# A change to a kernel

A Trainium2 kernel in raw Bass. Each change is traced through the code before it is run; then its result is given, and at the end why.

## The inputs

From the reference program:

~~~python
kernel_name = 'mk_perceiver_d1_seqx_r8_81eca4'
~~~

The reference program's inputs, by name, type and shape:

~~~text
x: float32 [1, 64, 128]
ctx_768: float32 [1, 6272, 96]
L0_xattn_Wq: float32 [128, 1024]
L0_xattn_Wk: float32 [96, 1024]
L0_xattn_Wv: float32 [96, 1024]
L0_xattn_Wout: float32 [1024, 128]
L0_xattn_bout: float32 [128]
L0_attn_Wq: float32 [128, 128]
L0_attn_Wk: float32 [128, 128]
L0_attn_Wv: float32 [128, 128]
L0_attn_Wo: float32 [128, 128]
L0_attn_qn_w: float32 [8]
L0_attn_kn_w: float32 [8]
L0_ffn_Wg: float32 [128, 8]
L0_ffn_W1: float32 [8, 128, 512]
L0_ffn_b1: float32 [8, 512]
L0_ffn_W2: float32 [8, 512, 128]
L0_ffn_b2: float32 [8, 128]
L0_ffn_Ws1: float32 [128, 512]
L0_ffn_bs1: float32 [512]
L0_ffn_Ws2: float32 [512, 128]
L0_ffn_bs2: float32 [128]
~~~

## The kernel

This version passes the check below. Parts that the changes do not touch are left out, as marked.

~~~python
from contextlib import ExitStack
import concourse.bass as bass
from concourse import mybir
F32 = mybir.dt.float32
F32R = mybir.dt.float32r
BF16 = mybir.dt.bfloat16
U32 = mybir.dt.uint32
ALU = mybir.AluOpType
ACT = mybir.ActivationFunctionType
AX = mybir.AxisListType
TOK, DM = 64, 128
KEYS, CD = 6272, 96
XH, XD = 8, 128
Q = XH * TOK
QB = Q // 128
TILE = 128
TPC = 7
CHUNK = TPC * TILE
NCH = KEYS // CHUNK
SPANS = [(0,)] + [(c, c + 1) for c in range(1, NCH, 2)]
NSP = len(SPANS)
R32, RHI, RLO = 3, 4, 3
HALF = CHUNK // 2
XSCALE = 1.5 * XD ** -0.5
SH, SD = 16, 8
NE, FF = 8, 512
FC = FF // 128
EPB = 2
# ... lines 29 to 39 stand in the diff
            return ctx.enter_context(nc.sbuf_tensor(name, shape, dt))
        def pb(name, shape, dt=F32):
            return ctx.enter_context(nc.psum_tensor(name, shape, dt))
        def sem(name):
            return ctx.enter_context(nc.semaphore(name))
        x_sb = sb("x_sb", [TOK, DM])
        xb = sb("xb", [2 * TOK, DM])
        warm = sb("warm", [128, 512], BF16)
        bout_b = sb("bout_b", [TOK, DM])
# ... lines 49 to 56 stand in the diff
        Bm = sb("Bm", [CD + 1, XH, DM + 1])
        ctx32 = [sb(f"ctx32_{p}", [CD, CHUNK]) for p in range(R32)]
        ctx_hi = [sb(f"ctx_hi_{p}", [CD + 1, CHUNK], F32R) for p in range(RHI)]
        ctx_lo = [sb(f"ctx_lo_{p}", [CD, CHUNK], F32R) for p in range(RLO)]
        val32 = [sb(f"val32_{p}", [128, TPC, CD + 1]) for p in range(2)]
        val_hi = [sb(f"val_hi_{p}", [128, TPC, CD + 1], F32R) for p in range(2)]
        val_lo = [sb(f"val_lo_{p}", [128, TPC, CD + 1], F32R) for p in range(2)]
        q_hi = [sb(f"q_hi_{p}", [CD + 1, Q], F32R) for p in range(2)]
        q_lo = sb("q_lo", [CD, Q], F32R)
        mx = [sb(f"mx_{p}", [128, QB]) for p in range(2)]
        m_run = [sb(f"m_run_{p}", [128, QB], F32R) for p in range(2)]
# ... lines 68 to 79 left out
        xnT = sb("xnT", [DM, 2 * TOK])
        xr = [sb(f"xr_{i}", [2 * TOK, DM]) for i in range(4)]
        x1 = sb("x1", [TOK, DM])
        rs_x = sb("rs_x", [2 * TOK, XH // 2])
# ... lines 84 to 93 left out
        qm = sb("qm", [128, 2, TOK])
        km = sb("km", [128, 8, TOK])
        vm = sb("vm", [128, 8, 17])
        smax = sb("smax", [128, 8])
        sd = sb("sd", [128, 8, TOK])
        pe_ = sb("pe_", [128, 8, TOK])
        pT = sb("pT", [128, 4, 128])
        rsum = sb("rsum", [128, 8])
        ao = sb("ao", [128, 8, 8])
# ... lines 103 to 109 stand in the diff
        sel_sb = sb("sel_sb", [8, 8 * TOK])
        halves = sb("halves", [TOK, 128])
        nlm = sb("nlm", [TOK, 1])
        le = sb("le", [TOK, NE])
        ls = sb("ls", [TOK, 1])
        lr = sb("lr", [TOK, 1])
        pr = sb("pr", [TOK, NE])
# ... lines 117 to 119 left out
        wsum = sb("wsum", [TOK, 1])
        wr = sb("wr", [TOK, 1])
        w2v = sb("w2v", [TOK, 2])
        c1 = sb("c1", [TOK, NE])
        c2 = sb("c2", [TOK, NE])
        cw = sb("cw", [TOK, NE + 1])
        cwd = sb("cwd", [TOK, NE, TOK])
# ... lines 127 to 135 stand in the diff
        PO = pb("PO", [128, 2, 512])
# ... lines 137 to 147 stand in the diff
        s_cv = [sem(f"val_{p}_loaded") for p in range(2)]
        s_ones = sem("constants_set")
        s_dz = sem("vector_constants_set")
        s_idr = sem("ident_rounded")
        s_ve = sem("variance_ready")
        s_pow = sem("inverse_root_ready")
        s_xn = sem("normed_ready")
        s_xnT_ps = sem("normed_transposed")
        s_xnT = sem("normed_T_ready")
# ... lines 157 to 175 left out
        s_ex = sem("probs_ready")
# ... lines 177 to 188 left out
        s_x1 = sem("x1_copied")
# ... lines 190 to 196 left out
        s_km = sem("k_masked")
        s_vm = sem("v_masked")
        s_ss = sem("self_scores_ready")
        s_sd = sem("self_scores_shifted")
        s_sp = sem("self_probs_ready")
        s_pt = sem("self_probs_transposed")
        s_ptc = sem("self_probs_T_ready")
# ... lines 204 to 219 left out
        s_th = sem("tanh_ready")
        s_hs = sem("silu_ready")
# ... lines 222 to 225 left out
        ident = cst[:, C_ID:C_ID + 128]
        block = ctx.enter_context(nc.Block())
        max_blocks, broadcast_after = {}, {}
        for s, span in enumerate(SPANS[:-1]):
            after = SPANS[s + 1]
            todo = [(c, b) for c in after for b in range(QB)]
            slots = [(span[0], t) for t in (0, 1, 2, 3, 3, 4, 5, 5)] if len(span) == 1 else \
                [(span[0], t) for t in (1, 2, 3, 4)] + [(span[1], t) for t in (0, 1, 2, 3)]
# ... lines 234 to 245 stand in the diff
            sp.dma_start(wo_x[:, :, :], wout).then_inc(s_wv, 16)
            sp.dma_start(val32[0][:, :, 0:CD], ctx_n[0]).then_inc(s_cv[0], 16)
            sp.dma_start(ctx32[1][:, :], ctx_t[:, 1, :]).then_inc(s_ct[1], 16)
            sp.dma_start(ctx32[2][:, :], ctx_t[:, 2, :]).then_inc(s_ct[2], 16)
            sp.dma_start(val32[1][:, :, 0:CD], ctx_n[1]).then_inc(s_cv[1], 16)
            sp.dma_start(wqkv_sb[:, :], wqkv).then_inc(s_aw, 16)
            sp.dma_start(woT_sb[:, :, :], wo_t).then_inc(s_aw, 16)
            sp.dma_start(nw[:, :], norm_w).then_inc(s_aw, 16)
            sp.dma_start(wg_sb[:, :], wg).then_inc(s_fb, 16)
            sp.dma_start(b1_sb[:, 0:NB, :], b1_rows).then_inc(s_fb, 16)
            sp.dma_start(b1_sb[0:FC, NB, :], bs1_rows).then_inc(s_fb, 16)
            sp.dma_start(b2_sb[:, :], b2_rows).then_inc(s_fb, 16)
            sp.dma_start(sel_sb[:, :], sel8).then_inc(s_fb, 16)
            sp.dma_start(w2_sb[:, NE, :, :], ws2).then_inc(s_fw2, 16)
            def load_ctx(c):
                sp.wait_ge(s_hi, c - R32 + 1)
                sp.wait_ge(s_lo, c - R32 + 1)
                sp.dma_start(ctx32[c % R32][:, :], ctx_t[:, c, :]).then_inc(s_ct[c % R32], 16)
            def load_val(c):
# ... lines 265 to 279 stand in the diff
        @block.gpsimd
        def _(pool):
            fills = [(expo[:, :], -0.5), (Bm[:, :, :], 0.0), (Bm[CD:CD + 1, :, DM:DM + 1], 1.0), (halves[:, :], 0.5),
# ... lines 283 to 294 stand in the diff
                    pool.wait_ge(s_sc, TPC * (c - RLO + 1))
                pool.tensor_tensor(ctx_lo[c % RLO][:, :], ctx32[c % R32][:, :],
                                   ctx_hi[c % RHI][0:CD, :].bitcast(F32), ALU.subtract).then_inc(s_lo, 1)
            def low_values(c):
                pool.wait_ge(s_vh, c + 1)
                if c >= 2:
                    pool.wait_ge(s_pv, TPC * (c - 1))
                pool.tensor_tensor(val_lo[c % 2][:, :, :], val32[c % 2][:, :, :],
                                   val_hi[c % 2][:, :, :].bitcast(F32), ALU.subtract).then_inc(s_vl, 1)
            def max_change(s):
                pool.wait_ge(s_mb, s + 1)
                if s == 0:
                    pool.wait_ge(s_dz, 3)
                if s >= 1:
# ... lines 309 to 333 stand in the diff
                    act.wait_ge(s_pv, TPC * (c - 1))
                act.activation(val_hi[c % 2][:, :, :], val32[c % 2][:, :, :], ACT.Copy).then_inc(s_vh, 1)
            for j in range(2):
                act.wait_ge(s_A_ps, j + 1)
                act.activation(A[:, 4 * j:4 * j + 4, :], PS[:, j, 0:4 * CD].rearrange("p (h c) -> p h c", h=4),
                               ACT.Copy, scale=XSCALE).then_inc(s_A, 1)
            act.wait_ge(s_q_ps, 1)
            act.activation(q_hi[0][0:CD, :], PO[0:CD, 0, :], ACT.Copy).then_inc(s_qh, 1)
            act.wait_ge(s_qh, 1)
            act.activation(q_hi[1][0:CD, :], q_hi[0][0:CD, :].bitcast(F32), ACT.Copy).then_inc(s_qh, 1)
            act.wait_ge(s_ones, 6 + RHI + 2)
            high_values(0)
            for j in range(2):
                act.wait_ge(s_B_ps, j + 1)
                act.activation(Bm[0:CD, 4 * j:4 * j + 4, 0:DM], PS[0:CD, j, :].rearrange("p (h c) -> p h c", h=4),
                               ACT.Copy).then_inc(s_B, 1)
            def max_rows(s):
                act.wait_ge(s_bc, s + 1)
                if s >= 2:
                    act.wait_ge(s_sc, tiles_before[s - 1])
# ... lines 354 to 359 stand in the diff
                for t in range(TPC):
                    n = TPC * c + t
                    act.wait_ge(s_sc, n + 1)
                    if n >= 3:
                        act.wait_ge(s_pv, n - 2)
                    act.activation(p_hi[n % 3][:, :], PS[:, n % 2, :], ACT.Exp).then_inc(s_eh, 1)
# ... lines 366 to 380 stand in the diff
            act.wait_ge(s_qkv, 1)
            act.activation(sq[:, :], PO[0:TOK, 0, 0:2 * DM], ACT.Square).then_inc(s_sq, 1)
# ... lines 383 to 390 stand in the diff
            for n, b in enumerate([NB] + list(range(NB))):
# ... lines 392 to 398 stand in the diff
            def link(ins):
                steps[0] += 1
                ins.then_inc(s_dve, 1)
                dve.wait_ge(s_dve, steps[0])
            def layer_norm(n, src, copies):
                link(dve.bn_stats(st[:, :], src))
                link(dve.bn_aggr(mv[:, :], st[:, :]))
                dve.tensor_scalar(ve[:, :], mv[:, 1:2], LN_EPS, None, ALU.add).then_inc(s_ve, 1)
                dve.wait_ge(s_pow, n)
                dve.tensor_scalar(xn[:, :], src, mv[:, 0:1], rstd[:, 0:1], ALU.subtract,
                                  ALU.mult).then_inc(s_xn, 1)
                dve.wait_ge(s_xnT_ps, n)
                if copies == 2:
                    dve.tensor_copy(xnT[:, :].rearrange("p (a t) -> p a t", a=2),
# ... lines 413 to 418 stand in the diff
            dve.memset(acc[:, :], 0.0).then_inc(s_dz, 1)
            dve.memset(xb[TOK:2 * TOK, :], 0.0).then_inc(s_dz, 1)
            dve.wait_ge(s_x, 16)
            layer_norm(1, x_sb[:, :], 1)
            def high_part(c):
                dve.wait_ge(s_ct[c % R32], 16 * (c // R32 + 1))
                if c >= RHI:
                    dve.wait_ge(s_sc, TPC * (c - RHI + 1))
                dve.tensor_copy(ctx_hi[c % RHI][0:CD, :], ctx32[c % R32][:, :]).then_inc(s_hi, 1)
            def reduce_block(c, b):
                dve.wait_ge(s_mm, QB * c + b + 1)
                if b == 0 and c >= 2:
                    dve.wait_ge(s_mc, c - 1)
                dve.tensor_reduce(mx[c % 2][:, b:b + 1], PM[:, b % 2, :, 0:HALF], AX.XY, ALU.max).then_inc(s_mr, 1)
            def running_max(c):
                dve.wait_ge(s_mr, QB * (c + 1))
                if c >= 1:
                    dve.wait_ge(s_mc, c)
                if c >= 2:
                    dve.wait_ge(s_bc, sum(span[-1] <= c - 2 for span in SPANS))
                dve.tensor_tensor(m_run[c % 2][:, :], mx[c % 2][:, :], m_run[1 - c % 2][:, :].bitcast(F32),
                                  ALU.max).then_inc(s_mc, 1)
            def low_probs(n):
                dve.wait_ge(s_ex, n + 1)
                if n >= 3:
# ... lines 444 to 449 stand in the diff
                    dve.wait_ge(s_cb, s)
                dve.tensor_tensor(acc[:, :], acc[:, :], alpha[:, :], ALU.mult).then_inc(s_am, 1)
            def add_sums(s):
                dve.wait_ge(s_am, s + 1)
                dve.wait_ge(s_pv, tiles_before[s + 1])
                dve.tensor_tensor(acc[:, :], acc[:, :], PO[0:CD + 1, s % 2, :], ALU.add).then_inc(s_cb, 1)
            dve.wait_ge(s_cst, 16)
# ... lines 457 to 469 stand in the diff
                for t in range(TPC):
                    low_probs(TPC * c + t)
                    if t == 0 and c + 3 < NCH:
                        high_part(c + 3)
                    if c == SPANS[s][0]:
                        if t == 2 and s >= 1:
                            add_sums(s - 1)
                        if t == 5:
                            scale_sums(s)
                    for item in max_blocks.get((c, t), []):
# ... lines 480 to 485 stand in the diff
                    dve.wait_ge(s_aw, 48)
                    link(dve.tensor_tensor(wn[:, :], nw[:, 0:1], nw[:, 1:2], ALU.mult))
                    link(dve.tensor_scalar(wmask[:, :], cst[:, C_ML:C_ML + 2], wn[:, 0:1], SD ** -0.5, ALU.mult,
                                           ALU.mult))
            add_sums(NSP - 1)
            dve.wait_ge(s_dz, 5)
            src = xb
            for g in range(XH // 2):
                Y = PM[:, g // 2, g % 2, 0:DM + 1]
                dve.wait_ge(s_y, g + 1)
                link(dve.reciprocal(rs_x[:, g:g + 1], Y[:, DM:DM + 1]))
                ins = dve.scalar_tensor_tensor(out=xr[g][:, :], in0=Y[:, 0:DM], scalar=rs_x[:, g:g + 1], in1=src[:, :],
                                               op0=ALU.mult, op1=ALU.add)
                if g == XH // 2 - 1:
                    ins.then_inc(s_fold, 1)
                else:
                    link(ins)
                src = xr[g]
            dve.wait_ge(s_x1p, 1)
            x1_ps = PS[0:TOK, 1, 0:DM]
            layer_norm(2, x1_ps, 2)
            dve.tensor_copy(x1[:, :], x1_ps).then_inc(s_x1, 1)
            dve.wait_ge(s_sq, 1)
            link(dve.tensor_reduce(ms[:, :], sq[:, :].rearrange("p (g d) -> p g d", d=SD), AX.X, ALU.add))
            dve.tensor_scalar(mse[:, :], ms[:, :], 1.0 / SD, RMS_EPS, ALU.mult, ALU.add).then_inc(s_mse, 1)
            dve.wait_ge(s_ones, 6 + RHI + 2)
            dve.tensor_tensor(vm[:, :, 0:16], PO[:, 0, 2 * DM:3 * DM].rearrange("p (g e) -> p g e", e=16),
                              cst[:, C_MV:C_MV + 8, None].to_broadcast([128, 8, 16]), ALU.mult).then_inc(s_vm, 1)
            dve.tensor_copy(vm[:, :, 16], cst[:, C_MV:C_MV + 8]).then_inc(s_vm, 1)
            dve.wait_ge(s_rt, 1)
            link(dve.reciprocal(rr[:, :], rroot[:, :]))
            dve.tensor_tensor(qkn[:, :].rearrange("p (g d) -> p g d", d=SD),
                              PO[0:TOK, 0, 0:2 * DM].rearrange("p (g d) -> p g d", d=SD),
                              rr[:, :, None].to_broadcast([TOK, 2 * SH, SD]), ALU.mult).then_inc(s_qkn, 1)
            dve.wait_ge(s_qkT, 1)
            dve.tensor_tensor(qm[:, :, :], PO[:, 1, None, 64:128].to_broadcast([128, 2, TOK]),
                              wmask[:, :, None].to_broadcast([128, 2, TOK]), ALU.mult).then_inc(s_qm, 1)
            for j in range(2):
                dve.tensor_tensor(km[:, 4 * j:4 * j + 4, :], PO[:, 1, None, 128:192].to_broadcast([128, 4, TOK]),
                                  cst[:, C_MR + 4 * j:C_MR + 4 * j + 4, None].to_broadcast([128, 4, TOK]),
# ... lines 526 to 535 stand in the diff
            for a in range(2):
                rows = slice(TOK * a, TOK * a + TOK)
                dve.tensor_tensor(ao[rows, :, :], O[rows, :, SD * a:SD * a + SD],
                                  rsum[rows, :, None].to_broadcast([TOK, 8, SD]), ALU.mult).then_inc(s_ao, 1)
            dve.wait_ge(s_aoT, 1)
            dve.tensor_copy(aoT[:, :, :], PO[0:DM // 2, 1, 192:320].rearrange("p (a t) -> p a t", a=2)).then_inc(s_aoTc, 1)
            dve.wait_ge(s_x1, 1)
            dve.wait_ge(s_pj, 1)
# ... lines 544 to 549 stand in the diff
            link(dve.reciprocal(lr[:, :], ls[:, :]))
            link(dve.tensor_scalar(pr[:, :], le[:, :], lr[:, 0:1], None, ALU.mult))
            link(dve.max(v8[:, :], pr[:, :]))
            dve.max_index(i8[:, :], v8[:, :], pr[:, :]).then_inc(s_dve, 1)
            steps[0] += 1
            link(dve.tensor_scalar(wsum[:, :], v8[:, 0:1], v8[:, 1:2], W_EPS, ALU.add, ALU.add))
            link(dve.reciprocal(wr[:, :], wsum[:, :]))
            dve.tensor_copy(if8[:, :], i8[:, 0:2]).then_inc(s_dve, 1)
            steps[0] += 1
            link(dve.tensor_scalar(w2v[:, :], v8[:, 0:2], wr[:, 0:1], None, ALU.mult))
            dve.tensor_scalar(c1[:, :], cst[0:TOK, C_IO:C_IO + NE], if8[:, 0:1], w2v[:, 0:1], ALU.is_equal,
                              ALU.mult).then_inc(s_dve, 1)
            steps[0] += 1
            link(dve.tensor_scalar(c2[:, :], cst[0:TOK, C_IO:C_IO + NE], if8[:, 1:2], w2v[:, 1:2], ALU.is_equal,
                                   ALU.mult))
            dve.tensor_tensor(cw[:, 0:NE], c1[:, :], c2[:, :], ALU.add).then_inc(s_cw, 1)
            dve.wait_ge(s_cw, 1)
            dve.tensor_tensor(cwd[:, :, :], cst[0:TOK, None, C_ID:C_ID + TOK].to_broadcast([TOK, NE, TOK]),
# ... lines 568 to 574 stand in the diff
            dve.tensor_copy(cwT[:, :], PO[0:NE + 1, 0, 0:TOK]).then_inc(s_cwTc, 1)
            for b in range(NB):
                silu(b + 1, b, 8 * TOK, PM[:, b // 2, b % 2, :])
# ... lines 578 to 584 stand in the diff
            dve.tensor_tensor(y[:, :], x2[:, :], PO[0:TOK, 1, 320:320 + DM], ALU.add).then_inc(s_fin, 1)
        @block.tensor
        def _(pe):
            def transpose_normed(n):
                pe.wait_ge(s_xn, n)
                pe.transpose(PO[:, 1, 0:TOK], xn[:, :], ident[0:TOK, 0:TOK]).then_inc(s_xnT_ps, 1)
# ... lines 591 to 611 stand in the diff
                    if c >= 1:
                        read = sum(span[-1] < c for span in SPANS)
                        pe.wait_ge(s_row, read)
                        pe.wait_ge(s_mb, read)
                if QB * c + b >= 2:
                    pe.wait_ge(s_mr, QB * c + b - 1)
                for j in range(2):
                    last = pe.matmul(PM[:, b % 2, j, 0:HALF], q_hi[0][0:CD, 128 * b:128 * b + 128],
                                     ctx_hi[c % RHI][0:CD, HALF * j:HALF * j + HALF], start=True, stop=True)
                last.then_inc(s_mm, 1)
            def max_broadcast(s):
                c = SPANS[s][-1]
                pe.wait_ge(s_mc, c + 1)
                for b in range(QB):
                    last = pe.matmul(PM[:, 0, 0, 128 * b:128 * b + 128],
                                     m_run[c % 2][:, b:b + 1].to_broadcast([128, 128]), ident_r[:, :],
                                     start=True, stop=True)
                last.then_inc(s_bc, 1)
            def score(n):
                c, t = n // TPC, n % TPC
# ... lines 632 to 635 left out
                if n >= 2:
                    pe.wait_ge(s_ex, n - 1)
                keys = slice(TILE * t, TILE * t + TILE)
                S = PS[:, n % 2, :]
                hi, lo, q = ctx_hi[c % RHI], ctx_lo[c % RLO], q_hi[span_of[c] % 2]
                pe.matmul(S, lo[:, keys], q[0:CD, :], start=True, stop=False)
                pe.matmul(S, hi[0:CD, keys], q_lo[:, :], start=False, stop=False)
                pe.matmul(S, hi[:, keys], q[:, :], start=False, stop=True).then_inc(s_sc, 1)
            def sum_values(n):
                c, t = n // TPC, n % TPC
                s = span_of[c]
                first, last = n == tiles_before[s], n == tiles_before[s + 1] - 1
# ... lines 648 to 653 left out
                O = PO[0:CD + 1, s % 2, :]
# ... lines 655 to 658 left out
                pe.matmul(O, hi, p_lo[n % 3][:, :], start=False, stop=last).then_inc(s_pv, 1)
            pe.wait_ge(s_ones, 6 + RHI + 2)
# ... lines 661 to 663 left out
            max_block(0, 1)
            pe.wait_ge(s_wv, 32)
            for j in range(2):
                for h in range(4 * j, 4 * j + 4):
                    last = pe.matmul(PS[0:CD, j, DM * (h % 4):DM * (h % 4) + DM], wvT[:, h, :], wo_x[:, h, :],
                                     start=True, stop=True)
# ... lines 670 to 676 stand in the diff
            for c in range(NCH):
                for t in range(TPC):
                    n = TPC * c + t
                    score(n)
                    if n >= 2:
                        sum_values(n - 2)
                    for item in max_blocks.get((c, t), []):
                        max_block(*item)
                    if (c, t) in broadcast_after:
# ... lines 686 to 691 stand in the diff
                    h = g + a * XH // 2
# ... lines 693 to 698 stand in the diff
            def biases(b):
                pe.matmul(PM[:, b // 2, b % 2, :], b1_sb[:, b, :], sel_sb[:, :], start=True, stop=False,
                          skip_group_check=True)
            pe.wait_ge(s_fb, 80)
            biases(0)
            biases(1)
            transpose_normed(2)
            pe.wait_ge(s_xnT, 2)
            pe.wait_ge(s_aw, 48)
# ... lines 708 to 729 stand in the diff
            last.then_inc(s_so, 1)
            pe.wait_ge(s_ao, 2)
            pe.transpose(PO[0:DM // 2, 1, 192:320], ao[:, :, :].rearrange("p g e -> p (g e)"), ident).then_inc(s_aoT, 1)
            pe.wait_ge(s_aoTc, 1)
# ... lines 734 to 750 stand in the diff
            pe.wait_ge(s_cwd, 1)
            pe.matmul(PS[:, 1, :], halves[:, :], cwd[:, :, :].rearrange("p e t -> p (e t)"),
                      start=True, stop=True).then_inc(s_cwb, 1)
            acc_y = PO[0:TOK, 1, 320:320 + DM]
            pe.wait_ge(s_cwTc, 1)
            pe.matmul(acc_y, cwT[:, :], b2_sb[:, :], start=True, stop=False)
            pe.wait_ge(s_fw2, 32)
            pe.wait_ge(s_ws2, 1)
            pe.wait_ge(s_hs, 1)
            for f in range(FC):
                pe.matmul(acc_y, hs[NB][:, TOK * f:TOK * f + TOK], w2_sb[:, NE, f, :], start=False, stop=False)
# ... lines 762 to 768 stand in the diff
    import numpy as np
    c = np.zeros((128, C_W), np.float32)
    c[:, C_ID:C_ID + 128] = np.eye(128)
    r = np.arange(128)
    h = r // SD
    for g in range(8):
# ... lines 775 to 778 left out
    c[:, C_IO:C_IO + NE] = np.arange(NE)
    c[:, C_FO:C_FO + TOK] = r[:, None] % TOK == np.arange(TOK)
    sel = np.repeat(np.eye(8, dtype=np.float32), TOK, axis=1)
    return c, sel
def kernel(**inputs):
    import numpy as np
    import concourse.bacc as bacc
    from concourse.bass_utils import run_bass_kernel_spmd
    g = {n.removeprefix("L0_"): np.asarray(a) for n, a in inputs.items()}
    ctx = g["ctx_768"][0].reshape(NCH, TILE, TPC, CD)
    v_cols = np.arange(DM).reshape(2, 8, SD).transpose(1, 0, 2).reshape(-1)
    consts, sel = _constants()
    arrays = {
# ... lines 792 to 799 stand in the diff
        "wqkv": np.concatenate([g["attn_Wq"].T, g["attn_Wk"].T, g["attn_Wv"].T[:, v_cols]], axis=1),
        "wo_t": g["attn_Wo"].T.reshape(2, DM // 2, DM).transpose(1, 0, 2),
        "norm_w": np.stack([np.tile(g["attn_qn_w"], SH), np.tile(g["attn_kn_w"], SH)], axis=1),
        "wg": g["ffn_Wg"],
        "w1": g["ffn_W1"].transpose(1, 0, 2),
        "w2": g["ffn_W2"].reshape(NE, FC, 128, DM).transpose(2, 0, 1, 3),
        "ws1": g["ffn_Ws1"],
        "ws2": g["ffn_Ws2"].reshape(FC, 128, DM).transpose(1, 0, 2),
        "b1_rows": g["ffn_b1"].reshape(NB, 8, 128).transpose(1, 0, 2),
        "bs1_rows": g["ffn_bs1"].reshape(FC, 128),
        "b2_rows": np.concatenate([g["ffn_b2"], g["ffn_bs2"][None]], axis=0),
        "consts": consts,
# ... lines 812 to 815 left out
    for name, a in arrays.items():
        a = np.ascontiguousarray(a)
        sent[f"in_{name}"] = a
        aps.append(nc.dram_tensor(f"in_{name}", a.shape, mybir.dt.from_np(a.dtype), kind="ExternalInput").ap())
    out = nc.dram_tensor("out", (TOK, DM), F32, kind="ExternalOutput").ap()
    build(nc, *aps, out)
    result = run_bass_kernel_spmd(nc, [sent], core_ids=[0])
    return result.results[0]["out"].reshape(1, TOK, DM)
~~~

## The check

Each version is built for the chip and then run in the instruction-level simulator with its race detector on. The run must end, and the outputs must be finite and agree with the reference within bounds. A version can fail by a data race, a semaphore race, a deadlock, NaN or inf, wrong values, a read of memory that it has not written, or a refusal by the build. The simulator fills memory that was never written with NaN and refuses most reads of bytes that still belong to an earlier tile. The race detector takes semaphore waits and drains, with what follows from them, as order. Queue order serves between TensorE's matmuls and transposes, except in the row-tile case below; on another engine it does not order a compute instruction's write after an earlier compute instruction's read, whatever the distance. It also counts as data races, when nothing orders them, two engines on one PSUM bank and 32-partition quadrant, reads included; two matmuls from different row tiles of one tiling mode into one bank and quadrant; and two Pool instructions in which different Q7 cores both read or both write the same 16 partitions, the cores being counted from each operand's start partition. A wait on an engine's compute instruction covers its earlier compute instructions. Most reads of SBUF or PSUM bytes last written under another tensor's name are refused, padding included.

## Change 1, to the kernel above

~~~diff
--- before.py
+++ after.py
@@ -29,11 +29,13 @@
 NB = NE // EPB
 LN_EPS, RMS_EPS, W_EPS, SHARED = 1e-5, 1.1920928955078125e-07, 1e-9, 0.1
 LOWEST = -3.0e38
+RW1 = 3
+SPLIT_SLOTS = [(2, 5), (3, 1), (3, 5), (4, 1), (4, 5), (5, 1), (5, 5), (6, 1), (6, 4)]
 WARM = 11
 C_ID, C_MR, C_ML, C_MV, C_IO = 0, 128, 136, 138, 146
 C_FO = 154
 C_W = 218
-def build(nc, x, ctx_n, ctx_t, wq_t, wk_t, wv_t, wout, bout, wqkv, wo_t, norm_w, wg, w1, w2, ws1, ws2,
+def build(nc, x, ctx_n, ctx_t, wqk_t, wv_t, wout, bout, wqkv, wo_t, norm_w, wg, w1, w2, ws1, ws2,
           b1_rows, bs1_rows, b2_rows, consts, sel8, out):
     with ExitStack() as ctx:
         def sb(name, shape, dt=F32):
@@ -49,8 +51,7 @@
         cst = sb("cst", [128, C_W])
         ident_r = sb("ident_r", [128, 128], F32R)
         expo = sb("expo", [TOK, 1])
-        wqT = sb("wqT", [128, XH, DM])
-        wkT = sb("wkT", [128, XH, CD])
+        wqk = sb("wqk", [128, XH, DM + CD])
         wvT = sb("wvT", [128, XH, CD])
         wo_x = sb("wo_x", [128, XH, DM])
         A = sb("A", [128, XH, CD])
@@ -103,7 +104,11 @@
         aoT = sb("aoT", [DM // 2, 2, TOK])
         x2 = sb("x2", [TOK, DM])
         wg_sb = sb("wg_sb", [DM, NE])
-        w1_sb = sb("w1_sb", [DM, NE + 1, FF])
+        w1_in = sb("w1_in", [DM, RW1, FF])
+        w1_rest = [sb(f"w1_rest_{i}", [DM, FF]) for i in range(2)]
+        w1_part = [sb(f"w1_part_{i}", [DM, NE + 1, FF], BF16) for i in range(3)]
+        x_part = [sb(f"x_part_{i}", [DM, TOK], BF16) for i in range(3)]
+        x_rest = sb("x_rest", [DM, TOK])
         w2_sb = sb("w2_sb", [128, NE + 1, FC, DM])
         b1_sb = sb("b1_sb", [8, NB + 1, 128])
         b2_sb = sb("b2_sb", [NE + 1, DM])
@@ -127,9 +132,8 @@
         dummy = sb("table_dummy", [1, 2])
         rroot = sb("rroot", [TOK, 2 * SH])
         cwT = sb("cwT", [NE + 1, TOK])
-        th = [sb(f"th_{b}", [128, 8 * TOK]) for b in range(NB + 1)]
+        th = [sb(f"th_{b}", [128, 8 * TOK]) for b in range(2)]
         hs = [sb(f"hs_{b}", [128, 8 * TOK]) for b in range(NB + 1)]
-        hw = [sb(f"hw_{b}", [128, 8 * TOK]) for b in range(NB)]
         y = sb("y", [TOK, DM])
         PM = pb("PM", [128, 2, 2, 512])
         PS = pb("PS", [128, 2, 512])
@@ -137,11 +141,14 @@
         s_x = sem("x_loaded")
         s_cst = sem("consts_loaded")
         s_bout = sem("bout_loaded")
-        s_wq = sem("wq_loaded")
-        s_wk = sem("wk_loaded")
+        s_wqk = [sem(f"wqk_{j}_loaded") for j in range(2)]
         s_wv = sem("wv_wout_loaded")
         s_aw = sem("attn_weights_loaded")
-        s_fw1 = sem("w1_loaded")
+        s_w1 = [sem(f"w1_{i}_loaded") for i in range(RW1)]
+        s_wh = sem("w1_high_ready")
+        s_wm = sem("w1_middle_ready")
+        s_wr = [sem("w1_rest_ready"), sem("w1_low_ready")]
+        s_xp = sem("x_part_ready")
         s_fw2 = sem("w2_loaded")
         s_fb = sem("ffn_small_loaded")
         s_ct = [sem(f"ctx32_{p}_loaded") for p in range(R32)]
@@ -234,12 +241,16 @@
             for slot, item in zip(slots, todo):
                 max_blocks.setdefault(slot, []).append(item)
             broadcast_after[(span[-1], TPC - 1 if len(span) == 1 else TPC - 2)] = s + 1
+        split_at = {}
+        for e in range(NE + 1):
+            split_at.setdefault(SPLIT_SLOTS[e], []).append(e)
         span_of = {c: s for s, span in enumerate(SPANS) for c in span}
         tiles_before = [TPC * span[0] for span in SPANS] + [TPC * NCH]
         @block.sync
         def _(sp):
             sp.dma_start(x_sb[:, :], x).then_inc(s_x, 16)
-            sp.dma_start(wkT[:, :, :], wk_t).then_inc(s_wk, 16)
+            sp.dma_start(cst[:, :], consts).then_inc(s_cst, 16)
+            sp.dma_start(wqk[:, 4:8, :], wqk_t[:, 4:8, :]).then_inc(s_wqk[1], 16)
             sp.dma_start(ctx32[0][:, :], ctx_t[:, 0, :]).then_inc(s_ct[0], 16)
             sp.dma_start(bout_b[:, :], bout.rearrange("(a n) -> a n", a=1).to_broadcast([TOK, DM])).then_inc(s_bout, 16)
             sp.dma_start(wvT[:, :, :], wv_t).then_inc(s_wv, 16)
@@ -265,15 +276,25 @@
                 sp.wait_ge(s_vh, c - 1)
                 sp.wait_ge(s_vl, c - 1)
                 sp.dma_start(val32[c % 2][:, :, 0:CD], ctx_n[c]).then_inc(s_cv[c % 2], 16)
+            def load_w1(e):
+                if e >= RW1:
+                    sp.wait_ge(s_wr[0], e - RW1 + 1)
+                sp.dma_start(w1_in[:, e % RW1, :], ws1 if e == NE else w1[:, e, :]).then_inc(s_w1[e % RW1], 16)
             load_ctx(3)
             load_val(2)
-            sp.dma_start(w1_sb[:, 0:NE, :], w1).then_inc(s_fw1, 16)
-            sp.dma_start(w1_sb[:, NE, :], ws1).then_inc(s_fw1, 16)
+            for e in range(RW1):
+                load_w1(e)
             sp.dma_start(w2_sb[:, 0:NE, :, :], w2).then_inc(s_fw2, 16)
             for c in range(3, NCH):
                 if c + 1 < NCH:
                     load_ctx(c + 1)
                 load_val(c)
+                for e in range(RW1, NE + 1):
+                    if SPLIT_SLOTS[e - RW1][0] == c - 1:
+                        load_w1(e)
+            for e in range(RW1, NE + 1):
+                if SPLIT_SLOTS[e - RW1][0] >= NCH - 1:
+                    load_w1(e)
             sp.wait_ge(s_fin, 1)
             sp.dma_start(out, y[:, :]).then_inc(s_out, 16)
             sp.wait_ge(s_out, 16)
@@ -283,12 +304,14 @@
                      (cw[:, NE:NE + 1], SHARED), (vm[:, :, 16:17], 0.0)]
             fills += [(ctx_hi[p][CD:CD + 1, :].bitcast(F32), 1.0) for p in range(RHI)]
             fills += [(val32[p][:, :, CD:CD + 1], 1.0) for p in range(2)]
-            for n, (place, value) in enumerate(fills):
-                pool.memset(place, value).then_inc(s_ones, 1)
-                pool.wait_ge(s_ones, n + 1)
             def inverse_root(n):
                 pool.wait_ge(s_ve, n)
                 pool.tensor_tensor(rstd[:, :], ve[:, :], expo[:, :], ALU.pow).then_inc(s_pow, 1)
+            for n, (place, value) in enumerate(fills):
+                if n == 2:
+                    inverse_root(1)
+                pool.memset(place, value).then_inc(s_ones, 1)
+                pool.wait_ge(s_ones, n + 1)
             def low_part(c):
                 pool.wait_ge(s_hi, c + 1)
                 if c >= RLO:
@@ -309,25 +332,35 @@
                     pool.wait_ge(s_al, s)
                 pool.tensor_tensor(m_diff[:, :], m_row[1 - s % 2][:, :], m_row[s % 2][:, :],
                                    ALU.subtract).then_inc(s_df, 1)
-            inverse_root(1)
             low_part(0)
             low_values(0)
             low_part(1)
             max_change(0)
             low_part(2)
+            def rests_of_w1(e):
+                pool.wait_ge(s_wh, e + 1)
+                if e >= 2:
+                    pool.wait_ge(s_wr[1], e - 1)
+                pool.tensor_tensor(w1_rest[e % 2][:, :], w1_in[:, e % RW1, :], w1_part[0][:, e, :],
+                                   ALU.subtract).then_inc(s_wr[0], 1)
+                pool.wait_ge(s_wm, e + 1)
+                pool.tensor_tensor(w1_part[2][:, e, :], w1_rest[e % 2][:, :], w1_part[1][:, e, :],
+                                   ALU.subtract).then_inc(s_wr[1], 1)
             for c in range(NCH):
                 if c + 1 < NCH:
                     low_values(c + 1)
                 if c + 3 < NCH:
                     low_part(c + 3)
+                for t in range(TPC):
+                    for e in split_at.get((c, t), []):
+                        rests_of_w1(e)
                 if c == SPANS[span_of[c]][-1] and span_of[c] + 1 < NSP:
                     max_change(span_of[c] + 1)
             inverse_root(2)
             inverse_root(3)
         @block.scalar
         def _(act):
-            act.dma_start(wqT[:, :, :], wq_t).then_inc(s_wq, 16)
-            act.dma_start(cst[:, :], consts).then_inc(s_cst, 16)
+            act.dma_start(wqk[:, 0:4, :], wqk_t[:, 0:4, :]).then_inc(s_wqk[0], 16)
             def high_values(c):
                 act.wait_ge(s_cv[c % 2], 16 * (c // 2 + 1))
                 if c >= 2:
@@ -354,6 +387,9 @@
                     act.wait_ge(s_df, s)
                 act.activation(q_hi[s % 2][CD:CD + 1, :], PM[CD:CD + 1, 0, 0, :], ACT.Copy, scale=-1.0).then_inc(s_row, 1)
                 act.activation(m_row[s % 2][:, :], PM[0:CD + 1, 0, 0, :], ACT.Copy).then_inc(s_mb, 1)
+            def high_w1(e):
+                act.wait_ge(s_w1[e % RW1], 16 * (e // RW1 + 1))
+                act.activation(w1_part[0][:, e, :], w1_in[:, e % RW1, :], ACT.Copy).then_inc(s_wh, 1)
             max_rows(0)
             for c in range(NCH):
                 s = span_of[c]
@@ -366,15 +402,17 @@
                     if n >= 2:
                         act.wait_ge(s_pl, n - 1)
                     act.activation(p32[n % 2][:, :], PS[:, n % 2, :], ACT.Exp).then_inc(s_ex, 1)
+                    if (c, t) in broadcast_after:
+                        max_rows(broadcast_after[(c, t)])
                     if t == 2 and c + 1 < NCH:
                         high_values(c + 1)
+                    for e in split_at.get((c, t), []):
+                        high_w1(e)
                     if t == 3 and c == SPANS[s][0]:
                         act.wait_ge(s_df, s + 1)
                         if s >= 1:
                             act.wait_ge(s_am, s)
                         act.activation(alpha[:, :], m_diff[:, :], ACT.Exp).then_inc(s_al, 1)
-                if c == SPANS[s][-1] and s + 1 < NSP:
-                    max_rows(s + 1)
             act.wait_ge(s_fw2, 32)
             act.activation(w2_sb[:, NE, :, :], w2_sb[:, NE, :, :], ACT.Copy, scale=0.5 * SHARED).then_inc(s_ws2, 1)
             act.activation(dummy[:, 0:1], cst[0:1, 0:1], ACT.Sqrt).then_inc(s_dm, 1)
@@ -383,8 +421,9 @@
             act.wait_ge(s_mse, 1)
             act.activation(rroot[:, :], mse[:, :], ACT.Sqrt).then_inc(s_rt, 1)
             act.activation(dummy[:, 1:2], cst[0:1, 0:1], ACT.Exp).then_inc(s_dm, 1)
-            act.wait_ge(s_sd, 1)
-            act.activation(pe_[:, :, :], sd[:, :, :], ACT.Exp).then_inc(s_sp, 1)
+            for j in range(2):
+                act.wait_ge(s_sd, j + 1)
+                act.activation(pe_[:, 4 * j:4 * j + 4, :], sd[:, 4 * j:4 * j + 4, :], ACT.Exp).then_inc(s_sp, 1)
             act.wait_ge(s_nl, 1)
             act.activation(le[:, :], PO[0:TOK, 0, 384:384 + NE], ACT.Exp, bias=nlm[:, 0:1],
                            accum_out=ls[:, :]).then_inc(s_le, 1)
@@ -392,7 +431,9 @@
                 w = FC * TOK if b == NB else 8 * TOK
                 src = PS[:, 0, 0:w] if b == NB else PM[:, b // 2, b % 2, :]
                 act.wait_ge(s_hid, n + 1)
-                act.activation(th[b][:, 0:w], src, ACT.Tanh, scale=0.5).then_inc(s_th, 1)
+                if n >= 2:
+                    act.wait_ge(s_hs, n - 1)
+                act.activation(th[n % 2][:, 0:w], src, ACT.Tanh, scale=0.5).then_inc(s_th, 1)
         @block.vector
         def _(dve):
             steps = [0]
@@ -413,6 +454,7 @@
                                     PO[:, 1, None, 0:TOK].to_broadcast([128, 2, TOK])).then_inc(s_xnT, 1)
                 else:
                     dve.tensor_copy(xnT[:, 0:TOK], PO[:, 1, 0:TOK]).then_inc(s_xnT, 1)
+                    dve.wait_ge(s_xnT, n)
             dve.memset(warm[:, :], 0.0).then_inc(s_wz, 1)
             dve.memset(m_run[1][:, :].bitcast(F32), LOWEST).then_inc(s_dz, 1)
             dve.memset(m_row[1][:, :], LOWEST).then_inc(s_dz, 1)
@@ -444,6 +486,9 @@
                     dve.wait_ge(s_pv, n - 2)
                 dve.tensor_tensor(p_lo[n % 3][:, :], p32[n % 2][:, :], p_hi[n % 3][:, :].bitcast(F32),
                                   ALU.subtract).then_inc(s_pl, 1)
+            def middle_w1(e):
+                dve.wait_ge(s_wr[0], e + 1)
+                dve.tensor_copy(w1_part[1][:, e, :], w1_rest[e % 2][:, :]).then_inc(s_wm, 1)
             def scale_sums(s):
                 dve.wait_ge(s_al, s + 1)
                 if s >= 1:
@@ -457,13 +502,12 @@
             dve.tensor_copy(ident_r[:, :], ident).then_inc(s_idr, 1)
             high_part(0)
             dve.wait_ge(s_dz, 4)
+            for b in range(QB):
+                reduce_block(0, b)
+            running_max(0)
             dve.wait_ge(s_qh, 1)
             dve.tensor_tensor(q_lo[:, :], PO[0:CD, 0, :], q_hi[0][0:CD, :].bitcast(F32), ALU.subtract).then_inc(s_ql, 1)
-            for b in range(QB):
-                reduce_block(0, b)
-                if b == 1:
-                    high_part(1)
-            running_max(0)
+            high_part(1)
             high_part(2)
             for c in range(NCH):
                 s = span_of[c]
@@ -480,6 +524,8 @@
                         reduce_block(*item)
                         if item[1] == QB - 1:
                             running_max(item[0])
+                    for e in split_at.get((c, t), []):
+                        middle_w1(e)
                 if c == 1:
                     dve.wait_ge(s_bout, 16)
                     dve.tensor_tensor(xb[0:TOK, :], x_sb[:, :], bout_b[:, :], ALU.add).then_inc(s_dz, 1)
@@ -526,10 +572,15 @@
                                   ALU.mult).then_inc(s_km, 1)
             dve.wait_ge(s_ss, 1)
             S = PS[:, 0, :].rearrange("p (g m) -> p g m", g=8)
-            link(dve.tensor_reduce(smax[:, :], S, AX.X, ALU.max))
-            dve.tensor_tensor(sd[:, :, :], S, smax[:, :, None].to_broadcast([128, 8, TOK]), ALU.subtract).then_inc(s_sd, 1)
-            dve.wait_ge(s_pt, 1)
-            dve.tensor_copy(pT[:, :, :], PS[:, 1, :].rearrange("p (g m) -> p g m", g=4)).then_inc(s_ptc, 1)
+            for j in range(2):
+                g = slice(4 * j, 4 * j + 4)
+                link(dve.tensor_reduce(smax[:, g], S[:, g, :], AX.X, ALU.max))
+                dve.tensor_tensor(sd[:, g, :], S[:, g, :], smax[:, g, None].to_broadcast([128, 4, TOK]),
+                                  ALU.subtract).then_inc(s_sd, 1)
+            for j in range(2):
+                dve.wait_ge(s_pt, j + 1)
+                src = PS[:, 1, 0:256] if j == 0 else PO[:, 1, 0:256]
+                dve.tensor_copy(pT[:, 2 * j:2 * j + 2, :], src.rearrange("p (g m) -> p g m", g=2)).then_inc(s_ptc, 1)
             dve.wait_ge(s_so, 1)
             O = PO[:, 0, 0:8 * 17].rearrange("p (g e) -> p g e", e=17)
             link(dve.reciprocal(rsum[:, :], O[:, :, 16]))
@@ -544,6 +595,12 @@
             dve.tensor_tensor(x2[:, :], x1[:, :], PO[0:TOK, 0, 256:384], ALU.add).then_inc(s_x2, 1)
             dve.wait_ge(s_x2, 1)
             layer_norm(3, x2[:, :], 1)
+            dve.tensor_copy(x_part[0][:, :], xnT[:, 0:TOK]).then_inc(s_xp, 1)
+            dve.wait_ge(s_xp, 1)
+            link(dve.tensor_tensor(x_rest[:, :], xnT[:, 0:TOK], x_part[0][:, :], ALU.subtract))
+            dve.tensor_copy(x_part[1][:, :], x_rest[:, :]).then_inc(s_xp, 1)
+            dve.wait_ge(s_xp, 2)
+            dve.tensor_tensor(x_part[2][:, :], x_rest[:, :], x_part[1][:, :], ALU.subtract).then_inc(s_xp, 1)
             dve.wait_ge(s_lg, 1)
             dve.tensor_reduce(nlm[:, :], PO[0:TOK, 0, 384:384 + NE], AX.X, ALU.max, negate=True).then_inc(s_nl, 1)
             dve.wait_ge(s_le, 1)
@@ -568,7 +625,7 @@
                               cw[:, 0:NE, None].to_broadcast([TOK, NE, TOK]), ALU.mult).then_inc(s_cwd, 1)
             def silu(n, b, w, src):
                 dve.wait_ge(s_th, n + 1)
-                dve.scalar_tensor_tensor(out=hs[b][:, 0:w], in0=th[b][:, 0:w], scalar=1.0, in1=src,
+                dve.scalar_tensor_tensor(out=hs[b][:, 0:w], in0=th[n % 2][:, 0:w], scalar=1.0, in1=src,
                                          op0=ALU.add, op1=ALU.mult).then_inc(s_hs, 1)
             silu(0, NB, FC * TOK, PS[:, 0, 0:FC * TOK])
             dve.wait_ge(s_cwT, 1)
@@ -578,7 +635,7 @@
                 dve.wait_ge(s_hs, b + 2)
                 dve.wait_ge(s_cwb, 1)
                 cwb = PS[:, 1, :].rearrange("p (e t) -> p e t", e=NE)[:, EPB * b:EPB * b + EPB, None, :]
-                dve.tensor_tensor(hw[b][:, :].rearrange("p (e f t) -> p e f t", e=EPB, f=FC),
+                dve.tensor_tensor(hs[b][:, :].rearrange("p (e f t) -> p e f t", e=EPB, f=FC),
                                   hs[b][:, :].rearrange("p (e f t) -> p e f t", e=EPB, f=FC),
                                   cwb.to_broadcast([128, EPB, FC, TOK]), ALU.mult).then_inc(s_hw, 1)
             dve.wait_ge(s_yn, 1)
@@ -591,21 +648,23 @@
             pe.wait_ge(s_wz, 1)
             for _ in range(WARM):
                 pe.matmul(PM[:, 0, 0, :], warm[:, 0:128], warm[:, :], start=True, stop=True)
-            pe.wait_ge(s_wq, 16)
-            pe.wait_ge(s_wk, 16)
+            pe.wait_ge(s_cst, 16)
+            transpose_normed(1)
             for j in range(2):
+                pe.wait_ge(s_wqk[j], 16)
                 for h in range(4 * j, 4 * j + 4):
-                    last = pe.matmul(PS[:, j, CD * (h % 4):CD * (h % 4) + CD], wqT[:, h, :], wkT[:, h, :],
+                    last = pe.matmul(PS[:, j, CD * (h % 4):CD * (h % 4) + CD], wqk[:, h, 0:DM], wqk[:, h, DM:DM + CD],
                                      start=True, stop=True)
                 last.then_inc(s_A_ps, 1)
-            pe.wait_ge(s_cst, 16)
-            transpose_normed(1)
             pe.wait_ge(s_xnT, 1)
             for h in range(XH):
                 if h % 4 == 0:
                     pe.wait_ge(s_A, h // 4 + 1)
                 last = pe.matmul(PO[0:CD, 0, TOK * h:TOK * h + TOK], A[:, h, :], xnT[:, 0:TOK], start=True, stop=True)
             last.then_inc(s_q_ps, 1)
+            def keep_warm(n, bank):
+                for _ in range(n):
+                    pe.matmul(bank, warm[:, 0:128], warm[:, :], start=True, stop=True)
             def max_block(c, b):
                 if b == 0:
                     pe.wait_ge(s_hi, c + 1)
@@ -670,7 +729,9 @@
                 last.then_inc(s_B_ps, 1)
             max_block(0, 2)
             max_block(0, 3)
+            keep_warm(8, PO[:, 1, :])
             max_broadcast(0)
+            keep_warm(3, PO[:, 1, :])
             pe.wait_ge(s_ql, 1)
             pe.wait_ge(s_qh, 2)
             pe.wait_ge(s_B, 2)
@@ -686,6 +747,8 @@
                         max_broadcast(broadcast_after[(c, t)])
             for n in range(TPC * NCH - 2, TPC * NCH):
                 sum_values(n)
+            pe.wait_ge(s_ex, TPC * NCH)
+            keep_warm(4, PS[:, 1, :])
             pe.wait_ge(s_cb, NSP)
             for g in range(XH // 2):
                 for a in range(2):
@@ -693,6 +756,7 @@
                     last = pe.matmul(PM[TOK * a:TOK * a + TOK, g // 2, g % 2, 0:DM + 1],
                                      acc[:, TOK * h:TOK * h + TOK], Bm[:, h, :], start=True, stop=True)
                 last.then_inc(s_y, 1)
+            keep_warm(7, PS[:, 0, :])
             pe.wait_ge(s_fold, 1)
             pe.matmul(PS[0:TOK, 1, 0:DM], cst[:, C_FO:C_FO + TOK], xr[XH // 2 - 1][:, :], start=True,
                       stop=True).then_inc(s_x1p, 1)
@@ -708,22 +772,30 @@
             pe.matmul(PO[:, 0, 0:3 * DM], xnT[:, :], wqkv_sb[:, :], start=True, stop=True).then_inc(s_qkv, 1)
             biases(2)
             biases(3)
+            keep_warm(4, PS[:, 0, :])
             pe.wait_ge(s_qkn, 1)
             pe.transpose(PO[:, 1, 64:128], qkn[:, 0:DM], ident[0:TOK, 0:TOK])
             pe.transpose(PO[:, 1, 128:192], qkn[:, DM:2 * DM], ident[0:TOK, 0:TOK]).then_inc(s_qkT, 1)
+            keep_warm(3, PS[:, 0, :])
             pe.wait_ge(s_qm, 1)
-            pe.wait_ge(s_km, 2)
-            pe.matmul(PS[:, 0, :], qm[:, :, :].rearrange("p a t -> p (a t)"),
-                      km[:, :, :].rearrange("p g m -> p (g m)"), start=True, stop=True).then_inc(s_ss, 1)
-            pe.wait_ge(s_sp, 1)
-            for g in range(4):
-                last = pe.transpose(PS[:, 1, 128 * g:128 * g + 128],
-                                    pe_[:, 2 * g:2 * g + 2, :].rearrange("p g m -> p (g m)"), ident)
-            last.then_inc(s_pt, 1)
+            for j in range(2):
+                pe.wait_ge(s_km, j + 1)
+                last = pe.matmul(PS[:, 0, 256 * j:256 * j + 256], qm[:, :, :].rearrange("p a t -> p (a t)"),
+                                 km[:, 4 * j:4 * j + 4, :].rearrange("p g m -> p (g m)"), start=True, stop=True)
+            last.then_inc(s_ss, 1)
+            pe.wait_ge(s_x1, 1)
+            keep_warm(6, PS[:, 1, :])
+            for j in range(2):
+                pe.wait_ge(s_sp, j + 1)
+                for g in range(2 * j, 2 * j + 2):
+                    bank = PS[:, 1, :] if j == 0 else PO[:, 1, :]
+                    last = pe.transpose(bank[:, 128 * (g % 2):128 * (g % 2) + 128],
+                                        pe_[:, 2 * g:2 * g + 2, :].rearrange("p g m -> p (g m)"), ident)
+                last.then_inc(s_pt, 1)
             pe.matmul(PS[:, 0, 0:FC * TOK], b1_sb[0:FC, NB, :], sel_sb[0:FC, 0:FC * TOK], start=True, stop=False,
                       skip_group_check=True)
             pe.wait_ge(s_vm, 2)
-            pe.wait_ge(s_ptc, 1)
+            pe.wait_ge(s_ptc, 2)
             for g in range(4):
                 last = pe.matmul(PO[:, 0, 34 * g:34 * g + 34], pT[:, g, :],
                                  vm[:, 2 * g:2 * g + 2, :].rearrange("p g e -> p (g e)"), start=True, stop=True)
@@ -734,17 +806,24 @@
             for a in range(2):
                 last = pe.matmul(PO[0:TOK, 0, 256:384], aoT[:, a, :], woT_sb[:, a, :], start=(a == 0), stop=(a == 1))
             last.then_inc(s_pj, 1)
+            keep_warm(7, PS[:, 1, :])
             transpose_normed(3)
             pe.wait_ge(s_xnT, 3)
             pe.matmul(PO[0:TOK, 0, 384:384 + NE], xnT[:, 0:TOK], wg_sb[:, :], start=True, stop=True).then_inc(s_lg, 1)
-            pe.wait_ge(s_fw1, 32)
+            pe.wait_ge(s_wh, NE + 1)
+            pe.wait_ge(s_wr[1], NE + 1)
             for b in [NB] + list(range(NB)):
-                blocks = FC if b == NB else 8
+                count = FC if b == NB else 8
                 bank = PS[:, 0, :] if b == NB else PM[:, b // 2, b % 2, :]
-                for j in range(blocks):
-                    e = NE if b == NB else EPB * b + j // FC
-                    last = pe.matmul(bank[:, TOK * j:TOK * j + TOK], w1_sb[:, e, 128 * (j % FC):128 * (j % FC) + 128],
-                                     xnT[:, 0:TOK], start=False, stop=(j == blocks - 1), skip_group_check=True)
+                for xp in range(3):
+                    pe.wait_ge(s_xp, xp + 1)
+                    for j in range(count):
+                        e = NE if b == NB else EPB * b + j // FC
+                        for wp in range(3 - xp):
+                            last = pe.matmul(bank[:, TOK * j:TOK * j + TOK],
+                                             w1_part[wp][:, e, 128 * (j % FC):128 * (j % FC) + 128],
+                                             x_part[xp][:, :], start=False, stop=(j == count - 1 and xp == 2),
+                                             skip_group_check=True)
                 last.then_inc(s_hid, 1)
             pe.wait_ge(s_cw, 1)
             pe.transpose(PO[0:NE + 1, 0, 0:TOK], cw[:, :], ident[0:TOK, 0:TOK]).then_inc(s_cwT, 1)
@@ -762,7 +841,7 @@
             for b in range(NB):
                 pe.wait_ge(s_hw, b + 1)
                 for j in range(8):
-                    last = pe.matmul(acc_y, hw[b][:, TOK * j:TOK * j + TOK], w2_sb[:, EPB * b + j // FC, j % FC, :],
+                    last = pe.matmul(acc_y, hs[b][:, TOK * j:TOK * j + TOK], w2_sb[:, EPB * b + j // FC, j % FC, :],
                                      start=False, stop=(b == NB - 1 and j == 7))
             last.then_inc(s_yn, 1)
 def _constants():
@@ -792,8 +871,8 @@
         "x": g["x"][0],
         "ctx_n": ctx,
         "ctx_t": ctx.transpose(3, 0, 2, 1).reshape(CD, NCH, CHUNK),
-        "wq_t": g["xattn_Wq"].reshape(DM, XH, XD).transpose(2, 1, 0),
-        "wk_t": g["xattn_Wk"].reshape(CD, XH, XD).transpose(2, 1, 0),
+        "wqk_t": np.concatenate([g["xattn_Wq"].reshape(DM, XH, XD), g["xattn_Wk"].reshape(CD, XH, XD)],
+                                axis=0).transpose(2, 1, 0),
         "wv_t": g["xattn_Wv"].reshape(CD, XH, XD).transpose(2, 1, 0),
         "wout": g["xattn_Wout"].reshape(XH, XD, DM).transpose(1, 0, 2),
         "bout": g["xattn_bout"],
~~~

### Trace

1. Hunks in order.
 - Constants: `RW1 = 3` and nine `SPLIT_SLOTS`. `wqT`/`wkT` merge into `wqk`.
 - `w1_sb` is replaced by `w1_in`, `w1_rest`, three bf16 `w1_part`, three `x_part` and `x_rest`.
 - `th` shrinks to 2 and `hw` goes. Semaphores `s_wqk`, `s_w1`, `s_wh`, `s_wm`, `s_wr`, `s_xp` arrive.
 - Sync: `cst` and half of `wqk` move here. `load_w1` is added inside the ctx/val loop.
 - Pool: `inverse_root(1)` moves into the fills; `rests_of_w1` is added.
 - Scalar: half of `wqk`, `high_w1`, `max_rows` moved into the tile loop, split softmax exp, `th` ring.
 - Vector: `wait_ge(s_xnT, n)`, `middle_w1`, q_lo reordered, softmax and pT split in two, `x_part` chain, `hs` in place.
 - Tensor: `transpose_normed(1)` earlier, `keep_warm` into PO/PS, split scores and transposes, six bf16 products per block.
 - Host: `wqk_t` concatenated.

2. Space. Added bytes per partition: 6144 + 4096 + 27648 + 384 + 256 = 38528. Removed: `w1_sb` 18432, `th` 6144, `hw` 8192, together 32768. Growth is 5760. `wqk` is 8 × 224 × 4 = 7168, as before. Some allocations are left out, so no exact total can be formed. The large printed tensors come to roughly 170 to 180 KB, and the Trainium skill's SBUF page gives about 208 KiB usable. No refusal is shown.

3. Start-up. Can `inverse_root(1)` at `n == 2` block the fills? It needs `s_ve` from DVE `layer_norm(1)`, which waits on `s_x` and has had only memsets before it. Fill 0 is `expo`, and its `s_ones` wait has passed. PE then transposes after `s_cst`, and DVE copies `xnT`. Nothing in that chain needs a later fill.
 The reordered DVE reads chunk 0's maxima before `q_lo`. PE issues all four `max_block(0, b)` without `s_ql`, so this advances. Each half of `wqk` has its own semaphore, and both waits of 16 match one DMA each.

4. `keep_warm(8, PO[:, 1, :])`: does another engine read that bank then? Its last reader is the `xnT` copy, and PE has passed `s_xnT` 1. DVE's `q_lo` reads PO bank 0, a different bank.

5. `max_rows` moves. `broadcast_after` is {(0,6):1, (2,5):2, (4,5):3}. At (0,6), Scalar has finished tile 6 and waits `s_bc` 2. PE issues that broadcast after `score(6)`, and DVE's maxima for chunks 1 and 2 sit at slots up to (0,5). `s_df` 1 comes from `max_change(0)` in the preamble. Chunk 0 advances.

6. The w1 loads on the sync queue. `load_w1(e)` holds `if e >= RW1: sp.wait_ge(s_wr[0], e - RW1 + 1)`. The trips are:
 - Before the loop: `load_ctx(3)`, `load_val(2)`, w1 0, 1, 2 (no wait).
 - c=3: `load_ctx(4)`, `load_val(3)`. The test `SPLIT_SLOTS[e - RW1][0] == c - 1` for e=3 reads (2,5)[0] = 2 == 2, so `load_w1(3)` comes here and waits `s_wr[0]` >= 1.
 - c=4: `load_ctx(5)`, `load_val(4)`, w1 4 and 5.
 - c=5: `load_ctx(6)`, w1 6 and 7; c=6: w1 8. The trailing loop finds none.
 Every expert is loaded once. `load_ctx(5)`, however, stands behind a wait for `s_wr[0]` >= 1.

7. Who produces `s_wr[0]` 1? Pool's `rests_of_w1(0)`, called for split slot (2,5), first waits `s_wh` 1. That comes from Scalar's `high_w1(0)`, issued only at (c,t) = (2,5), after tile n = 19's two Exps.

8. Can Scalar reach n = 19 without ctx chunk 5? DVE at c=2, t=0 runs `low_probs(14)` and then `if t == 0 and c + 3 < NCH: high_part(c + 3)`, which is `high_part(5)`. That waits `s_ct[2]` >= 16*(5//3+1) = 32. Chunk 2's load gave 16; only `load_ctx(5)` gives the rest.
 With DVE held there, `s_pl` stops at 15. Scalar's p32 Exp waits `s_pl` >= n-1: n=16 needs 15 and passes, n=17 needs 16 and stops. Tile 17 is (2,3), before (2,5).

9. Could an earlier call open the ring? `s_wr[0]` is incremented only in `rests_of_w1`, and `split_at` has no key before (2,5). The sync queue's printed calls issue chunk 5 only at loop c=4. The left-out tensor lines cannot supply this Vector-side load.
 The cycle is: sync at `load_w1(3)` needs Pool; Pool needs Scalar's `high_w1(0)`; Scalar at n=17 needs DVE's `low_probs(15)`; DVE in `high_part(5)` needs sync's `load_ctx(5)`. It closes whatever the timing, since each wait stands in its own stream's program order.

10. The load before it: does c=3 already hang? `load_ctx(4)` needs `s_hi` and `s_lo` 2, met in the preamble. `load_val(3)` needs `s_vh` and `s_vl` 2, met in chunk 0. `high_part(3)` and `high_part(4)` at c=0 and c=1 therefore get their data, so the stall comes in chunk 2.

11. Remaining places, later in the run.
 - `keep_warm(4, PS[:, 1, :])` follows `s_ex` 49, after Scalar's last reads of both PS banks.
 - `keep_warm(6, PS[:, 1, :])` follows `s_x1`, which covers DVE's reads of `x1_ps`.
 - Transposes into PO bank 1 follow `s_km` 2 and hence DVE's reads there; `aoT` follows `s_ptc` 2.
 - The bias matmul into PS bank 0 follows `s_sp` 2, hence both `s_sd`, hence the score reads.
 - Ring `th`: n=2 waits `s_hs` 1, the read of `th[0]`.
 - `w1_part[1]` is covered by `s_wr[1]` 9 through `s_wm`. `x_part` and `w1_part` are both bf16, and the six products keep nearly fp32 accuracy.
 - The open groups in PM and PS bank 0 meet no `start=True` before the hidden matmuls finish.

12. Weighing. The start-up and first two chunks show no race or unwritten read, and nothing printed gives a refusal. The cycle of step 9 is met on every schedule around tile 17. The forecast is a hang: sync waits at `load_w1(3)` ahead of the `load_ctx(5)` that the engines need to reach slot (2,5).

Verdict before the run: it deadlocks (chance of passing: 3 in 100).

### Result

The version deadlocked.

~~~text
DeadlockException: Deadlock detected!
simulate(): machine quiescent with 40 timeline(s) still parked — deadlock:
  core 0 I-1337: parked on SemWait { wait: SyncWait { sync_type: semaphore, id: 140, ant_name: Some("max_reduced"), wait_mode: sem_ge_imm, wait_value: Some(17), wait_reg: None }, receive_overhead_ns: 29 }
  core 0 I-1362: parked on Dev
~~~

## Trying a fix

Step 9 found this cycle. `max_reduced` 17 is PE's wait in `max_block(4, 2)`: DVE sits in `high_part(5)` before reducing (4, 0). A second cycle lies behind it: `middle_w1(1)` at (3, 1) needs Pool, whose `low_part(6)` first needs `s_sc` 28. Both orders need mending.

~~~diff
--- before.py
+++ after.py
@@ -291,8 +291,8 @@
                 load_val(c)
                 for e in range(RW1, NE + 1):
-                    if SPLIT_SLOTS[e - RW1][0] == c - 1:
+                    if SPLIT_SLOTS[e - RW1][0] == c - 2:
                         load_w1(e)
             for e in range(RW1, NE + 1):
-                if SPLIT_SLOTS[e - RW1][0] >= NCH - 1:
+                if SPLIT_SLOTS[e - RW1][0] >= NCH - 2:
                     load_w1(e)
             sp.wait_ge(s_fin, 1)
@@ -350,9 +350,9 @@
                 if c + 1 < NCH:
                     low_values(c + 1)
-                if c + 3 < NCH:
-                    low_part(c + 3)
                 for t in range(TPC):
                     for e in split_at.get((c, t), []):
                         rests_of_w1(e)
+                if c + 3 < NCH:
+                    low_part(c + 3)
                 if c == SPANS[span_of[c]][-1] and span_of[c] + 1 < NSP:
                     max_change(span_of[c] + 1)
~~~

`load_ctx(5)` now precedes `load_w1(3)`; the shifted trailing test still issues w1 8. Pool serves the splits of chunks 2 and 3 before `low_part(5)` and `low_part(6)`, first needed by scores 35 and 42. `low_values(c + 1)` stays first, and its `s_vh` comes from Scalar at t = 2, which DVE's count at t = 1 still permits. No space or count changes. The risk is a later race or wrong value that the deadlock hid. Chance of passing: 84 in 100.

The patched version passed the check.

The run confirms that both reorderings together end without a race or wrong values; neither hunk was run alone, and the patched version was not run on a chip. The patch cures the fault. It gives up some lead: each waiting `load_w1` is issued one loop trip later, the last one after the loop, and `low_part(5)` and `low_part(6)` start after the splits of chunks 2 and 3. Moving slot (3, 1) of `SPLIT_SLOTS` to (3, 5) would be another place to mend the second cycle (not run).

## Why change 1 failed

The rule comes from the code: each engine waits in its own program order, so a wait holds back everything behind it on that queue. Before the change, the w1 loads waited for nothing, and DVE waited for no split on Pool, so `low_part(6)` could wait for the scores of chunk 3 without harm.

With `middle_w1(1)` at (3, 1), DVE cannot go on to `low_probs(23)`, and the later scores of chunk 3 that Pool awaits cannot all follow. No run showed this second cycle alone.

A chip would hang too; the Trainium skill's page on debugging hangs names unsatisfiable semaphore waits as a cause (not run).

The trace in hindsight. The forecast was right, and steps 6 and 7 decided it, with the wait of `high_part(5)` in step 8: `load_ctx(5)` stands behind `load_w1(3)`. Step 8 is false in "n=17 needs 16 and stops": Scalar meets `act.wait_ge(s_sc, n + 1)` first, 18, and `score(17)` is held behind `max_block(4, 2)`. Step 9 repeats it in "Scalar at n=17 needs DVE's `low_probs(15)`"; the first link met runs through PE to `reduce_block(4, 0)`. Pool's link in step 9 is not the first met either: `low_part(5)` at c=2 stands ahead of `rests_of_w1(0)` and waits `s_hi` 6 from the same `high_part(5)`. The cycle still closes.

The trace missed the second cycle, `low_part(6)` ahead of `rests_of_w1(1)`; the patched version does not have it. The patched version settles the space doubt of step 2 and the access and precision closings of step 11 for the simulator, as the repair leaves those lines alone.

To carry over. When waiting loads or split steps are put into in-order queues, check for each wait what stands behind it on that queue, and whether the engine that must satisfy the wait needs it first; after one cycle, test the other engines' orders too.
